# A change to a kernel

A Trainium2 kernel in raw Bass. Each change is traced through the code before it is run; then its result is given, and at the end why.

## The inputs

The reference program's inputs, by name, type and shape:

~~~text
x: float32 [4, 256, 128]
ctx_512: float32 [4, 1601, 64]
L0_attn_Wq: float32 [128, 256]
L0_attn_Wk: float32 [128, 256]
L0_attn_Wv: float32 [128, 256]
L0_attn_Wo: float32 [256, 128]
L0_xattn_Wk: float32 [128, 128]
L0_xattn_bk: float32 [128]
L0_xattn_Wq: float32 [128, 128]
L0_xattn_bq: float32 [128]
L0_xattn_Wv: float32 [128, 128]
L0_xattn_bv: float32 [128]
L0_xattn_Wck: float32 [64, 128]
L0_xattn_bck: float32 [128]
L0_xattn_Wcq: float32 [128, 128]
L0_xattn_bcq: float32 [128]
L0_xattn_Wcv: float32 [64, 128]
L0_xattn_bcv: float32 [128]
L0_xattn_Wp: float32 [128, 128]
L0_xattn_bp: float32 [128]
L0_ffn_gate_W: float32 [8, 128]
L0_ffn_W_gate: float32 [8, 512, 128]
L0_ffn_W_up: float32 [8, 512, 128]
L0_ffn_W_down: float32 [8, 128, 512]
L1_attn_w_qkv: float32 [3072, 128]
L1_attn_w_fproj: float32 [64, 32]
L1_attn_b_fproj: float32 [64]
L1_attn_w_out: float32 [128, 1024]
L1_attn_b_out: float32 [128]
L1_xattn_ln1_g: float32 [128]
L1_xattn_ln1_b: float32 [128]
L1_xattn_ln2_g: float32 [128]
L1_xattn_ln2_b: float32 [128]
L1_xattn_a1_wq: float32 [16, 128, 32]
L1_xattn_a1_wk: float32 [16, 128, 32]
L1_xattn_a1_wv: float32 [16, 128, 32]
L1_xattn_a1_li1_w: float32 [512, 128]
L1_xattn_a1_li1_b: float32 [128]
L1_xattn_a1_lnx_g: float32 [128]
L1_xattn_a1_lnx_b: float32 [128]
L1_xattn_a1_lny_g: float32 [128]
L1_xattn_a1_lny_b: float32 [128]
L1_xattn_a1_ln3_g: float32 [128]
L1_xattn_a1_ln3_b: float32 [128]
L1_xattn_a1_li2_w: float32 [128, 512]
L1_xattn_a1_li2_b: float32 [512]
L1_xattn_a1_li3_w: float32 [512, 128]
L1_xattn_a1_li3_b: float32 [128]
L1_xattn_a2_wq: float32 [16, 128, 32]
L1_xattn_a2_wk: float32 [16, 64, 32]
L1_xattn_a2_wv: float32 [16, 64, 32]
L1_xattn_a2_li1_w: float32 [512, 128]
L1_xattn_a2_li1_b: float32 [128]
L1_xattn_a2_lnx_g: float32 [128]
L1_xattn_a2_lnx_b: float32 [128]
L1_xattn_a2_lny_g: float32 [64]
L1_xattn_a2_lny_b: float32 [64]
L1_xattn_a2_ln3_g: float32 [128]
L1_xattn_a2_ln3_b: float32 [128]
L1_xattn_a2_li2_w: float32 [128, 512]
L1_xattn_a2_li2_b: float32 [512]
L1_xattn_a2_li3_w: float32 [512, 128]
L1_xattn_a2_li3_b: float32 [128]
L1_ffn_centroids: float32 [8, 128]
L1_ffn_ln_g: float32 [8, 128]
L1_ffn_ln_b: float32 [8, 128]
L1_ffn_w1: float32 [8, 512, 128]
L1_ffn_b1: float32 [8, 512]
L1_ffn_w2: float32 [8, 128, 512]
L1_ffn_b2: float32 [8, 128]
~~~

## The kernel

This version passes the check below. Parts that the changes do not touch are left out, as marked.

~~~python
import itertools
from contextlib import ExitStack
import numpy as np
import concourse.bass as bass
from concourse import mybir
F32 = mybir.dt.float32
BF16 = mybir.dt.bfloat16
ALU = mybir.AluOpType
ACT = mybir.ActivationFunctionType
AX = mybir.AxisListType
P = 128
B = 4
N = 256
C = 128
CC = 64
T_CTX = 1601
# ... lines 17 to 19 left out
H = 16
# ... lines 21 to 28 left out
EXP_LN = "natural_log_exp_and_others"
# ... lines 30 to 36 left out
        self.base = CREDIT
    def at(self, n):
        return n + self.base
# ... lines 40 to 43 left out
        self.sems = {}
def columns(widths):
    at, n = {}, 0
    for name, w in widths:
        at[name] = (n, w)
# ... lines 49 to 70 left out
def rounds(eng, end, n, body):
    assert end % n == 0 and end > n
    with eng.Fori(0, end // n) as i:
        for r in range(n):
            body(i * n + r, r)
def stage_setup(nc, k, ctx, d):
    def sb(name, shape, dt=F32):
        return ctx.enter_context(nc.sbuf_tensor(name, shape, dt))
    k.ps = ctx.enter_context(nc.psum_tensor("ps", [P, 8, 512], F32))
# ... lines 80 to 102 left out
        k.sems[name] = Sem(ctx, nc, name)
    sems = k.sems
# ... lines 105 to 118 left out
            f = sems["filled"]
# ... lines 120 to 142 left out
    sems["filled"].passed(16)
def stage_norm(nc, k, src, dst, gain=None, shift=None):
    vec, act = k.sems["vec"], k.sems["act"]
# ... lines 146 to 222 left out
class Scratch:
    def __init__(self, nc, name, D, T, which, exact=False, thin=False):
        self.D, self.T = D, T
# ... lines 226 to 228 left out
        self.R = D * self.spp
# ... lines 230 to 253 left out
        for ps, slot, n, part, rep in self.moves:
            i = tile[:, part:part + 1, :].broadcast_to([P, n, width]) if rep else tile[:, part:part + n, :]
            sp.dma_start(self.ap[ps, bass.ds(row0, P), slot:slot + n, col0:col0 + width], i).then_inc(sem.s, 16)
    def load_pairs(self, sp, sem, dst, s, G, low):
        R, D = self.R, self.D
# ... lines 259 to 267 left out
        for half in range(2):
            at = 64 * half
            sp.dma_start(dst[at:at + low, :, :], v[half][0:low]).then_inc(sem.s, 16)
            sp.dma_start(dst[at + low + 2:at + 2 + R, :, :], v[half][low:R]).then_inc(sem.s, 16)
    def load(self, sp, sem, dst, s, G):
        D, R = self.D, self.R
# ... lines 274 to 280 left out
        for ps in range(self.passes):
            v = self.ap[ps].rearrange("r s t -> (r s) t")[bass.ds(s * (G * R), G * R), :]
            sp.dma_start(dst[0:R, ps, :, :], v.rearrange("(g r) t -> r g t", g=G)).then_inc(sem.s, 16)
class Values:
    def __init__(self, nc, name, D, T):
        self.D, self.T = D, T
        self.DP = max(D, 32)
        self.G = P // self.DP
# ... lines 289 to 294 left out
LAG = 2
def stage_project(nc, k, name, heads, values):
    mm, read, act, vec, pool = (k.sems[n] for n in ("mm", "read", "act", "vec", "pool"))
# ... lines 298 to 303 left out
    before = []
# ... lines 305 to 307 left out
    if values:
        vsrc, vw, vbias, vals = values
        D, DP = vals.D, vals.DP
    with ExitStack() as ctx:
# ... lines 312 to 321 left out
        with nc.Block() as block:
# ... lines 323 to 333 left out
            def _(a):
                for u in range(U + LAG):
# ... lines 336 to 343 left out
                    if u >= LAG:
                        w_ = u - LAG
                        a.wait_ge(pool.s, pool.at(w_ + 1))
                        a.activation(part[:, w_ % RING, 1, :], rest[:, w_ % RING, :], ACT.Copy).then_inc(act.s, 1)
            @block.vector
            def _(v):
                for u in range(U + LAG):
# ... lines 351 to 354 left out
                    if u >= LAG:
                        w_ = u - LAG
                        v.wait_ge(act.s, act.at(seconds(w_, U)))
                        v.tensor_tensor(part[:, w_ % RING, 2, :], rest[:, w_ % RING, :], part[:, w_ % RING, 1, :],
                                        ALU.subtract).then_inc(vec.s, 1)
                for t in range(NV):
# ... lines 361 to 366 left out
                    else:
                        v.tensor_tensor(o, i, vbias.rearrange("p (h d) -> p h d", d=D), ALU.add).then_inc(read.s, 1)
# ... lines 369 to 399 left out
def stage_attention(nc, k, name, T, scale, mask, qs, ks, vals, out):
# ... lines 401 to 403 left out
    passes, R, G, DP = qs.passes, qs.R, vals.G, vals.DP
    paired = cross and passes == 1 and R == 48
    SR = 64 if fp32 else 32 if paired else 96
    NSH = 1 if fp32 else 2
    RS = R if fp32 or paired else SR
    KR = R + NSH
    GC = G // 2 if paired else G
    ident = k.ident if fp32 else k.identb
    NS = BH // G
    KT = KT_CTX if cross else 2
    NBUF = 4
    CW = 401
    if cross:
        slots = [(qt, g, 1, c) for g in range(G) for qt in range(2) for c in range(4)]
        if paired:
# ... lines 419 to 423 left out
        slots = [(qt, g, 2, 0) for qt in range(2) for g in range(0, G, 2)]
    groups = [[kt] for kt in range(KT)] if G == 4 else [[0, 1]]
    NG = len(groups)
    folded = DP > vals.D
# ... lines 428 to 445 stand in the diff
            return ctx.enter_context(nc.sbuf_tensor(name + "_" + n, shape, dtype))
        TOP = 64 + KR if paired else SR + NSH
        qb = sb("qb", [TOP, NBUF, passes, GC, N], dt)
        kflat = sb("kb", [TOP, NBUF * passes * GC * T], dt)
        kb = kflat[:, :].rearrange("p (n a g t) -> p n a g t", n=NBUF, a=passes, g=GC)
        qz = sb("qz", [TOP, NBUF, GC, N], dt) if paired else None
# ... lines 452 to 457 left out
        sums = sb("sums", [P, 2, 2 * N])
# ... lines 459 to 472 left out
        with nc.Block() as block:
            @block.sync
            def _(sp):
                def load_qk(s, buf):
                    if paired:
                        qs.load_pairs(sp, ops[buf], qz[:, buf, :, :], s, G, SR)
                        ks.load_pairs(sp, ops[buf], kb[:, buf, 0, :, :], s, G, SR)
                        qs.load_pairs(sp, ops[buf], qb[:, buf, 0, :, :], s, G, SR)
                        return
                    for dst, scr in ((qb, qs), (kb, ks)):
                        scr.load(sp, ops[buf], dst[:, buf, :, :, :], s, G)
                def load_values(s, vb):
                    v = vals.ap[bass.ds(s, 1), :, :].rearrange("s t c -> (s t) c")
                    n = (KT - 1) * P if cross else T
                    sp.dma_start(vs[:, vb, 0:n // P, :],
                                 v[0:n, :].rearrange("(k p) c -> p k c", p=P)).then_inc(arrived[vb].s, 16)
                    if cross:
                        sp.dma_start(vs[0:TAIL, vb, KT - 1, :], v[n:T, :]).then_inc(arrived[vb].s, 16)
                def load(s, buf, more=NBUF):
                    sp.wait_ge(probs_used.s, s * NG + probs_used.base)
                    if more > 2:
# ... lines 494 to 505 stand in the diff
            @block.tensor
            def _(pe):
                def score_slot(s, buf, j):
                    if j == 0:
                        pe.wait_ge(ops[buf].s, (s - buf) * (16 * NDMA // NBUF) + (16 * NDMA + ops[buf].base))
                    pe.wait_ge(scores_read.s, (s * NSL + (j - 1)) + scores_read.base)
                    if slots[j] is None:
                        spread_denominators(s, (buf + 1) % 2, buf * NSL + j)
                        return
                    qt, g0, ng, c = slots[j]
                    bank = k.ps[:, (buf * NSL + j) % 2, :]
# ... lines 517 to 541 left out
                def transposed_scores(s, buf, grp):
                    ring = (buf * NG + grp) % 2
                    if grp == 0:
                        pe.wait_ge(shift_in.s, (s + 1) + shift_in.base)
                    pe.wait_ge(exp_done.s, (s * NG + (grp - 1)) + exp_done.base)
# ... lines 547 to 565 left out
                def weigh(s, buf, grp, between=()):
                    ring = (buf * NG + grp) % 2
                    pe.wait_ge(exp_done.s, (s * NG + (grp + 1)) + exp_done.base)
                    if grp == 0:
                        pe.wait_ge(out_read.s, s + out_read.base)
                        pe.wait_ge(arrived[buf % 2].s,
                                   (s - buf % 2) * (8 * NVD) + (16 * NVD + arrived[buf % 2].base))
                    if mask == "after":
                        pe.wait_ge(masked.s, (s * NG + (grp + 1)) + masked.base)
                    for kt in groups[grp]:
                        rows = tile_rows(kt)
                        last = kt == KT - 1
                        for ones in (False,) if folded else (False, True):
                            for g in range(G):
# ... lines 580 to 583 left out
                                if ones or mask != "after":
                                    ins = pe.matmul(o[:, q0:N], w, pr, start=(kt == 0 and not ones), stop=last,
                                                    skip_group_check=True)
# ... lines 587 to 589 left out
                                if kt == 1:
                                    ins = pe.matmul(o[:, 0:P], w, pr[:, 0:P], start=False, stop=last,
                                                    skip_group_check=True)
# ... lines 593 to 595 left out
                    ins.then_inc(probs_used.s, 1)
                def spread_denominators(m, par, index):
                    pe.wait_ge(out_read.s, (m - 2) + out_read.base)
                    pe.matmul(k.ps[:, index % 2, 0:N], k.spread[:, :], sums[:, par, 0:N],
                              start=True, stop=True).then_inc(scores.s, 1)
                def last_denominators(s):
                    index = NS * NSL + (s - (NS - 2))
                    pe.wait_ge(scores_read.s, index - 1 + scores_read.base)
                    spread_denominators(s + 2, (s - 1) % 2, index)
                def step(s, buf, more=NBUF):
                    for grp in range(NG):
                        here = range(grp * NSL // NG, (grp + 1) * NSL // NG) if more > 1 else ()
                        n = len(here)
                        a_, b_ = (n, n) if NG == 1 else (max(0, n - 2), max(0, n - 1)) if cross else ((n + 1) // 2,) * 2
                        ahead, middle, beside = here[0:a_], here[a_:b_], here[b_:]
                        if NG == 1 and more > 0:
                            shift_rows(s + 1, buf + 1)
                        for j in ahead:
                            score_slot(s + 2, (buf + 2) % NBUF, j)
                        if grp < NG - 1:
                            transposed_scores(s, buf, grp + 1)
                        elif more > 0:
                            transposed_scores(s + 1, (buf + 1) % NBUF, 0)
                        for j in middle:
                            score_slot(s + 2, (buf + 2) % NBUF, j)
                        if NG > 1 and grp == 0 and more > 0:
                            shift_rows(s + 1, buf + 1)
# ... lines 623 to 630 stand in the diff
                shift_rows(0, 0)
                transposed_scores(0, 0, 0)
                rounds(pe, NS - NBUF, NBUF, step)
                for r in range(NBUF):
                    step(NS - NBUF + r, r, more=NBUF - 1 - r)
                if folded:
# ... lines 637 to 651 stand in the diff
                        if cross:
                            i, o = bank[:, 0:CW], mxp[:, qt * G + g0, c:c + 1]
                        else:
                            n = P if mask == "causal" and qt == 0 else N
# ... lines 656 to 663 stand in the diff
                        v.tensor_reduce(mx[:, buf % 2, :], mxp[:, :, :], AX.X, ALU.max).then_inc(vec.s, 1)
                        v.wait_ge(vec.s, s * VI + (1 + vec.base))
                    if fp32:
                        v.tensor_scalar(high, mx[:, buf % 2, :], -1.0, None, ALU.mult).then_inc(negmax.s, 1)
                    else:
                        v.tensor_scalar(high, mx[:, buf % 2, :], -1.0, None, ALU.mult).then_inc(vec.s, 1)
# ... lines 670 to 703 stand in the diff
                for r in range(NBUF):
                    both(NS - NBUF + r, r, more=(r < NBUF - 3))
            @block.scalar
            def _(a):
                def shift(s, buf):
                    a.wait_ge(shift_t.s, (s + 1) + shift_t.base)
                    for g in range(0, G, 2):
                        to = (qb[32 * g + SR:32 * g + SR + NSH, buf, 0, :, :] if paired
                              else qb[SR:SR + NSH, buf, 0, g:g + 2, :])
# ... lines 713 to 719 stand in the diff
                        n = G * P if mask == "causal" and grp == 1 else len(groups[grp]) * G * N
                        a.wait_ge(st_ready.s, (s * NG + (grp + 1)) + st_ready.base)
                        a.wait_ge(probs_used.s, (s * NG + (grp - 1)) + probs_used.base)
                        banks = k.ps[:, 2 + 2 * ring:4 + 2 * ring, :].rearrange("p a b -> p (a b)")
                        a.activation(prob[0:rows, ring, 0:n], banks[0:rows, 0:n], ACT.Exp,
# ... lines 725 to 746 stand in the diff
                    g_.memset(ones_of_k(64 + SR), ONES).then_inc(filled.s, 1)
                if RS == R and not paired:
                    g_.memset(kb[SR:SR + NSH, :, 0, :, :] if fp32 else ones_of_k(SR), 1.0 if fp32 else ONES).then_inc(
                        filled.s, 1)
                g_.wait_ge(filled.s, filled.at(NF))
                def masks(s, buf):
                    keep = k.keep_kq[:, :].unsqueeze(1).broadcast_to([P, G, P])
                    for kt in range(2):
                        ring = (buf * NG + kt) % 2
                        g_.wait_ge(exp_done.s, (s * NG + (kt + 1)) + exp_done.base)
                        g_.wait_ge(probs_used.s, (s * NG + (kt - 1)) + probs_used.base)
                        i = prob[:, ring, :].rearrange("p (g n) -> p g n", g=G)
# ... lines 759 to 765 stand in the diff
                    if mask == "after" and more:
                        masks(s + 1, (buf + 1) % NBUF)
                    divide(s, buf)
                if mask == "after":
                    masks(0, 0)
                rounds(g_, NS - NBUF, NBUF, both)
                for r in range(NBUF):
# ... lines 773 to 779 stand in the diff
def stage_long(nc, k, name, scale, qs, ks, vals, spare, out):
    NS, G, KT, NBUF, SLOTS, EARLY = BH // 4, 4, KT_CTX, 4, 16, 6
    SR, KR, LOADS = 32, 50, 36
    (scores, scores_read, negmax, shift_t, shift_in, st_ready, exp_done, probs_used, out_read, spread_t, logged, inverted,
     divided, vec, filled, vfilled, widened) = (k.sems[n] for n in (
         "scores", "scores_read", "negmax", "shift_t", "shift_in", "st_ready", "exp_done", "probs_used", "out_read", "mm2",
         "act", "inverted", "divided", "vec", "filled", "vfilled", "pool"))
# ... lines 787 to 801 left out
    with ExitStack() as ctx:
        def sb(n, shape, dtype=F32):
            return ctx.enter_context(nc.sbuf_tensor(name + "_" + n, shape, dtype))
        qb = sb("qb", [64 + KR, NBUF, 2, N], BF16)
        qz = sb("qz", [64 + KR, NBUF, 2, N], BF16)
        kflat = sb("kb", [64 + KR, NBUF * 2 * T_CTX], BF16)
        kb = kflat[:, :].rearrange("p (n g t) -> p n g t", n=NBUF, g=2)
# ... lines 809 to 813 left out
        sums = sb("sums", [P, 2, N])
# ... lines 815 to 818 left out
        with nc.Block() as block:
# ... lines 820 to 836 left out
            def _(g_):
                for r in (SR, 64 + SR):
                    g_.memset(qz[r:r + 2, 0, :, :], 0.0).then_inc(filled.s, 1)
                g_.memset(kflat[64 + SR:64 + SR + 2, 0:2 * T_CTX].bitcast(F32), ONES).then_inc(filled.s, 1)
                g_.wait_ge(filled.s, filled.at(3))
                g_.memset(vs[:, :, :, :], 1.0).then_inc(filled.s, 1)
                g_.wait_ge(filled.s, filled.at(4))
                def widen(s):
                    b, j = divmod(s, 4)
                    if s > 1:
                        g_.wait_ge(probs_used.s, probs_used.at((s - 1) * KT))
# ... lines 848 to 853 left out
                for r in (SR, 64 + SR):
                    g_.memset(qz[r:r + 2, 1:NBUF, :, :], 0.0).then_inc(filled.s, 1)
                g_.memset(kflat[64 + SR:64 + SR + 2, 2 * T_CTX:].bitcast(F32), ONES).then_inc(filled.s, 1)
                g_.wait_ge(filled.s, filled.at(7))
                for s in range(NS):
                    if s + 1 < NS:
                        widen(s + 1)
                    g_.wait_ge(inverted.s, inverted.at(s + 1))
                    g_.tensor_tensor(out[:, s * N:(s + 1) * N], sums[:, s % 2, :], inv[:, s % 2, :],
                                     ALU.mult).then_inc(divided.s, 1)
            @block.tensor
            def _(pe):
                def free(unit):
# ... lines 867 to 871 left out
                    elif kind == "shift":
                        pe.wait_ge(shift_in.s, shift_in.at(2 * n + 2))
                    else:
                        pe.wait_ge(logged.s, logged.at(n + 1))
                def plain_scores(i):
                    s, j = divmod(i, SLOTS)
                    gg, qt, c = j // 8, j // 4 % 2, j % 4
                    if i == SLOTS:
                        pe.wait_ge(filled.s, filled.at(7))
                        pe.wait_ge(vfilled.s, vfilled.at(2))
                    if j == 0:
                        pe.wait_ge(ops[s % NBUF].s, ops[s % NBUF].at(16 * LOADS * (s // NBUF + 1)))
                    if i > 1:
                        pe.wait_ge(scores_read.s, scores_read.at(i - 1))
# ... lines 886 to 900 left out
                def transposed_scores(n):
                    s, t = divmod(n, KT)
                    rows = tile_rows(t)
                    if t == 0:
                        pe.wait_ge(shift_in.s, shift_in.at(2 * s + 2))
# ... lines 906 to 915 left out
                def weigh(n):
# ... lines 917 to 919 left out
                    if t == 0:
                        pe.wait_ge(out_read.s, out_read.at(s))
# ... lines 922 to 926 left out
                    ins.then_inc(probs_used.s, 1)
                def denominators(s):
                    unit = ("spread", s, 0)
                    free(unit)
                    pe.wait_ge(out_read.s, out_read.at(s + 1))
                    pe.matmul(k.ps[:, bank(unit), 0:N], k.spread[:, :], sums[:, s % 2, :],
                              start=True, stop=True).then_inc(spread_t.s, 1)
                pe.wait_ge(filled.s, filled.at(3))
                pe.wait_ge(vfilled.s, vfilled.at(1))
# ... lines 936 to 977 left out
            def _(a):
# ... lines 979 to 986 left out
                def exponent(n, h):
# ... lines 988 to 991 left out
                    a.activation(prob[0:rows, n % 3, h, :], k.ps[0:rows, bank(("part", n, h)), :], ACT.Exp,
                                 scale=scale).then_inc(exp_done.s, 1)
                def results(s):
                    a.wait_ge(probs_used.s, probs_used.at((s + 1) * KT))
                    if s > 1:
                        a.wait_ge(divided.s, divided.at(s - 1))
                    a.activation(sums[:, s % 2, :], k.ps[:, 6, 0:N], ACT.Copy).then_inc(out_read.s, 1)
                def invert(s):
                    a.wait_ge(spread_t.s, spread_t.at(s + 1))
                    a.activation(lg[:, s % 2, :], k.ps[:, bank(("spread", s, 0)), 0:N], ACT.Ln).then_inc(logged.s, 1)
                    a.wait_ge(logged.s, logged.at(s + 1))
                    a.activation(inv[:, s % 2, :], lg[:, s % 2, :], ACT.Exp, scale=-1.0).then_inc(inverted.s, 1)
# ... lines 1004 to 1020 left out
    mm2, vec = k.sems["mm2"], k.sems["vec"]
# ... lines 1022 to 1050 left out
def stage_project_rotary(nc, k, w1, wf, q, kk, vv, spare):
    mm, mm2, act, vec, turn, pool = (k.sems[n] for n in ("mm", "mm2", "act", "vec", "read", "pool"))
# ... lines 1053 to 1058 left out
    with ExitStack() as ctx:
# ... lines 1060 to 1078 left out
        with nc.Block() as block:
# ... lines 1080 to 1131 left out
            def _(a):
                for n, (t, half) in enumerate(vunits):
                    a.wait_ge(mm2.s, mm2.at(n + 1))
                    a.activation(vv[:, t, half * 512:(half + 1) * 512], k.ps[:, 4 + n % 4, :],
                                 ACT.Copy).then_inc(act.s, 1)
# ... lines 1137 to 1142 left out
def stage_wide(nc, k, name, scale, q, kk, vv, spare, out):
    NS, D = B * 8, 64
    (scores, scores_read, negmax, shift_t, shift_in, st_ready, exp_done, probs_used, sums_used, out_read, logged, inverted,
     divided, added, vec) = (k.sems[n] for n in (
         "scores", "scores_read", "negmax", "shift_t", "shift_in", "st_ready", "exp_done", "probs_used", "mm2", "out_read",
         "act", "inverted", "divided", "pool", "vec"))
    with ExitStack() as ctx:
        def sb(n, shape, dtype=F32):
            return ctx.enter_context(nc.sbuf_tensor(name + "_" + n, shape, dtype))
# ... lines 1152 to 1158 stand in the diff
        inv = spare[:, 0:2 * N].rearrange("p (n c) -> p n c", n=2)
        def head(h):
            return slice(D * h, D * h + D)
        def at(s):
            return s // 8, s % 8
        with nc.Block() as block:
# ... lines 1165 to 1168 left out
            def _(v):
                v.memset(onesb[:, :], 1.0)
# ... lines 1171 to 1173 left out
        with nc.Block() as block:
            @block.tensor
            def _(pe):
                def plain_scores(s):
                    b, j = at(s)
                    if s > 0:
                        pe.wait_ge(scores_read.s, scores_read.at(2 * s))
# ... lines 1181 to 1186 left out
                def shift_rows(s):
                    pe.wait_ge(negmax.s, negmax.at(s + 1))
                    pe.wait_ge(shift_in.s, shift_in.at(s))
                    for qt in range(2):
                        for h in range(2):
                            ins = pe.matmul(k.ps[head(h), 7, qt * P:(qt + 1) * P], negm[:, s % 2, 2 * h + qt, :],
                                            k.identb[:, :], start=True, stop=True)
                    ins.then_inc(shift_t.s, 1)
                def transposed_scores(s):
                    b, j = at(s)
                    if s > 1:
                        pe.wait_ge(exp_done.s, exp_done.at(s - 1))
                    pe.wait_ge(shift_in.s, shift_in.at(s + 1))
                    for t in range(2):
# ... lines 1201 to 1210 stand in the diff
                    pe.wait_ge(exp_done.s, exp_done.at(s + 1))
                    pe.wait_ge(out_read.s, out_read.at(s))
                    for t in range(2):
                        for h in range(2):
                            ins = pe.matmul(k.ps[head(h), 6, 0:N], vv[:, 2 * b + t, j * P + h * D:j * P + (h + 1) * D],
                                            prob[:, s % 3, h, t, :], start=(t == 0), stop=(t == 1), skip_group_check=True)
                    ins.then_inc(probs_used.s, 1)
                    pe.wait_ge(added.s, added.at(s + 1))
                    for h in range(2):
                        ins = pe.matmul(k.ps[head(h), 6, N:2 * N], k.ones[:, 0:D], both[:, s % 2, h, :],
                                        start=False, stop=True, skip_group_check=True)
# ... lines 1222 to 1232 left out
            def _(v):
                for s in range(NS):
                    for h in range(2):
                        v.wait_ge(scores.s, scores.at(2 * s + h + 1))
                        v.tensor_reduce(mx[:, s % 2, 2 * h:2 * h + 2], k.ps[:, h, :].rearrange("p (q n) -> p q n", q=2),
                                        AX.X, ALU.max).then_inc(scores_read.s, 1)
                    v.wait_ge(scores_read.s, scores_read.at(2 * s + 2))
# ... lines 1240 to 1247 left out
            def _(a):
                def exponent(s):
                    a.wait_ge(st_ready.s, st_ready.at(s + 1))
                    if s > 2:
                        a.wait_ge(probs_used.s, probs_used.at(s - 2))
                        a.wait_ge(added.s, added.at(s - 2))
                    b0 = 2 + s % 2 * 2
                    a.activation(prob[:, s % 3, :, :, :].rearrange("p h t n -> p (h t n)"),
                                 k.ps[:, b0:b0 + 2, :].rearrange("p a b -> p (a b)"), ACT.Exp,
                                 scale=scale).then_inc(exp_done.s, 1)
                def shift(s):
# ... lines 1259 to 1265 stand in the diff
                        a.wait_ge(divided.s, divided.at(s - 1))
                    a.activation(sums[:, s % 2, N:2 * N], k.ps[:, 6, N:2 * N], ACT.Ln).then_inc(logged.s, 1)
                    a.activation(sums[:, s % 2, 0:N], k.ps[:, 6, 0:N], ACT.Copy).then_inc(out_read.s, 1)
                    a.wait_ge(logged.s, logged.at(s + 1))
                    a.activation(inv[:, s % 2, :], sums[:, s % 2, N:2 * N], ACT.Exp, scale=-1.0).then_inc(inverted.s, 1)
# ... lines 1271 to 1278 left out
            def _(g_):
# ... lines 1280 to 1285 left out
                def divide(s):
                    g_.wait_ge(inverted.s, inverted.at(s + 1))
                    g_.wait_ge(out_read.s, out_read.at(s + 1))
                    g_.tensor_tensor(out[:, s * N:(s + 1) * N], sums[:, s % 2, 0:N], inv[:, s % 2, :],
                                     ALU.mult).then_inc(divided.s, 1)
# ... lines 1291 to 1299 left out
def stage_project_resident(nc, k, units, vsrc, vw, vv):
    mm, act, vec = (k.sems[n] for n in ("mm", "act", "vec"))
# ... lines 1302 to 1305 left out
    with nc.Block() as block:
# ... lines 1307 to 1322 left out
        def _(a):
            for u in range(0, len(jobs), 2):
                a.wait_ge(mm.s, mm.at(u + 1))
                a.activation(place(u), k.ps[:, u % 8, :], ACT.Copy).then_inc(act.s, 1)
# ... lines 1327 to 1334 left out
def stage_narrow(nc, k, name, scale, q, kk, vv, out):
    NS, G, D = B * 4, 4, 32
    (scores, scores_read, negmax, shift_t, shift_in, st_ready, exp_done, probs_used, out_read, logged, inverted, divided,
     masked, vec) = (k.sems[n] for n in (
         "scores", "scores_read", "negmax", "shift_t", "shift_in", "st_ready", "exp_done", "probs_used", "out_read", "act",
         "inverted", "divided", "masked", "vec"))
    with ExitStack() as ctx:
        def sb(n, shape, dtype=F32):
            return ctx.enter_context(nc.sbuf_tensor(name + "_" + n, shape, dtype))
# ... lines 1344 to 1350 stand in the diff
        inv = sb("inv", [P, 2, N])
        def head(g):
            return slice(D * g, D * g + D)
        with nc.Block() as block:
            @block.gpsimd
# ... lines 1356 to 1358 left out
            def _(v):
                v.memset(onesb[:, :], 1.0)
            @block.scalar
            def _(a):
                a.preload_act_table_set(EXP_LN)
        with nc.Block() as block:
            @block.tensor
            def _(pe):
                def plain_scores(s, pair):
                    b, j = divmod(s, 4)
                    if s > 0 or pair > 0:
                        pe.wait_ge(scores_read.s, scores_read.at(2 * s + pair))
                    for qt in range(2):
                        for h in range(2):
                            g = 2 * pair + h
                            ins = pe.matmul(k.ps[:, h, qt * N:(qt + 1) * N], q[head(g), j, b * N + qt * P:b * N + (qt + 1) * P],
                                            kk[head(g), j, b * N:(b + 1) * N], start=True, stop=True)
                    ins.then_inc(scores.s, 1)
                def shift_rows(s):
                    pe.wait_ge(negmax.s, negmax.at(s + 1))
                    pe.wait_ge(shift_in.s, shift_in.at(s))
                    for qt in range(2):
                        for g in range(G):
                            ins = pe.matmul(k.ps[head(g), 7, qt * P:(qt + 1) * P], negm[:, s % 2, qt, g, :],
                                            k.identb[:, :], start=True, stop=True)
                    ins.then_inc(shift_t.s, 1)
                def transposed_scores(s):
                    b, j = divmod(s, 4)
                    pe.wait_ge(exp_done.s, exp_done.at(s))
                    pe.wait_ge(shift_in.s, shift_in.at(s + 1))
# ... lines 1389 to 1398 stand in the diff
                    pe.wait_ge(masked.s, masked.at(2 * s + 2))
                    pe.wait_ge(out_read.s, out_read.at(s))
                    for t in range(2):
                        for g in range(G):
                            w = vv[:, 2 * b + t, j * P + g * D:j * P + (g + 1) * D]
                            ins = pe.matmul(k.ps[head(g), 6, t * P:(t + 1) * P], w, pm[:, s % 2, t, g, :],
                                            start=(t == 0), stop=(t == 0), skip_group_check=True)
                    for g in range(G):
                        w = vv[:, 2 * b + 1, j * P + g * D:j * P + (g + 1) * D]
                        ins = pe.matmul(k.ps[head(g), 6, 0:P], w, prob[:, s % 2, g, 1, 0:P], start=False, stop=True,
                                        skip_group_check=True)
# ... lines 1410 to 1413 left out
                    ins.then_inc(probs_used.s, 1)
# ... lines 1415 to 1426 left out
            def _(v):
                def maxima(s, pair):
                    v.wait_ge(scores.s, scores.at(2 * s + pair + 1))
                    v.tensor_reduce(mx[:, s % 2, 2 * pair:2 * pair + 2, :],
                                    k.ps[:, 0:2, :].rearrange("p h (q n) -> p h q n", q=2), AX.X,
                                    ALU.max).then_inc(scores_read.s, 1)
                def split(s):
                    v.wait_ge(scores_read.s, scores_read.at(2 * s + 2))
# ... lines 1435 to 1442 left out
                def masks(s):
                    keep = k.keep_kq[:, :].unsqueeze(1).broadcast_to([P, G, P])
                    v.wait_ge(exp_done.s, exp_done.at(s + 1))
                    if s > 1:
                        v.wait_ge(probs_used.s, probs_used.at(s - 1))
                    for t in range(2):
                        v.tensor_tensor(pm[:, s % 2, t, :, :], prob[:, s % 2, :, t, t * P:(t + 1) * P], keep,
                                        ALU.mult).then_inc(masked.s, 1)
                def divide(s):
                    v.wait_ge(inverted.s, inverted.at(s + 1))
                    v.wait_ge(out_read.s, out_read.at(s + 1))
                    v.tensor_tensor(out[:, s * N:(s + 1) * N], sums[:, s % 2, 0:N], inv[:, s % 2, :],
                                    ALU.mult).then_inc(divided.s, 1)
                for s in range(-3, NS):
# ... lines 1457 to 1462 left out
                    if s + 3 < NS:
                        maxima(s + 3, 1)
# ... lines 1465 to 1467 left out
            def _(a):
                def exponent(s):
                    a.wait_ge(st_ready.s, st_ready.at(s + 1))
                    if s > 1:
                        a.wait_ge(probs_used.s, probs_used.at(s - 1))
                    a.activation(prob[:, s % 2, :, :, :].rearrange("p g t n -> p g (t n)"), k.ps[:, 2:6, :], ACT.Exp,
                                 scale=scale).then_inc(exp_done.s, 1)
                def shift(s):
# ... lines 1476 to 1482 stand in the diff
                        a.wait_ge(divided.s, divided.at(s - 1))
                    a.activation(sums[:, s % 2, N:2 * N], k.ps[:, 6, N:2 * N], ACT.Ln).then_inc(logged.s, 1)
                    a.activation(sums[:, s % 2, 0:N], k.ps[:, 6, 0:N], ACT.Copy).then_inc(out_read.s, 1)
                    a.wait_ge(logged.s, logged.at(s + 1))
                    a.activation(inv[:, s % 2, :], sums[:, s % 2, N:2 * N], ACT.Exp, scale=-1.0).then_inc(inverted.s, 1)
# ... lines 1488 to 1494 left out
    for s_, n_ in ((scores, 2 * NS), (scores_read, 2 * NS), (negmax, NS), (shift_t, NS), (shift_in, NS), (st_ready, NS),
# ... lines 1496 to 1521 left out
        self.index = {slot: n for n, slot in enumerate(self.reads)}
# ... lines 1523 to 1531 left out
class ContextRows:
    def __init__(self, nc, k, ctx, ctx_rows, cT):
        def sb(n, shape, dtype=F32):
            return ctx.enter_context(nc.sbuf_tensor("c1_" + n, shape, dtype))
        self.k, self.source, self.cT = k, ctx_rows, cT
        self.loaded, self.cleared, self.turned, self.kept, self.vec, self.act = (
            k.sems[n] for n in ("rows_in", "rows_cleared", "rows_turned", "rows_kept", "rows_vec", "rows_act"))
# ... lines 1539 to 1553 left out
    def moments(self, v, n):
        b, step = divmod(n, 6)
# ... lines 1556 to 1574 left out
    def roots(self, a):
        a.wait_ge(self.vec.s, self.vec.at(6 * B))
        a.activation(self.lg[:, :, :], self.var[:, :, :], ACT.Ln, bias=self.k.eps[:, 0:1]).then_inc(self.act.s, 1)
        a.wait_ge(self.act.s, self.act.at(1))
        a.activation(self.rs[:, :, :], self.lg[:, :, :], ACT.Exp, scale=-0.5).then_inc(self.act.s, 1)
    def scaled(self, v, n):
# ... lines 1581 to 1583 left out
        v.tensor_tensor(self.both[:, b % 2, :, half * CC:(half + 1) * CC], self.rows[:, b, :, :],
                        self.rs[:, b, :].unsqueeze(2).broadcast_to([P, KT_CTX, CC]), ALU.mult).then_inc(self.vec.s, 1)
# ... lines 1586 to 1606 left out
def stage_cross(nc, k, name, scale, cT, wk, wv, srcT, wq, q, qh, ql, both, out):
    NS = B * 4
    G = 4
    W = KT_CTX * P
    turns = Turns(NS, KT_CTX)
    (scores, scores_read, made, taken, negmax, st_ready, exp_done, probs_used, out_read, logged, inverted, divided,
     split, vec, added, asked, copied, parted, stored, first, first_read) = (k.sems[n] for n in (
# ... lines 1614 to 1632 left out
    with ExitStack() as ctx:
        def sb(n, shape, dtype=F32):
            return ctx.enter_context(nc.sbuf_tensor(name + "_" + n, shape, dtype))
# ... lines 1636 to 1638 left out
        kb = sb("kb", [96, 2, G, T_CTX], BF16)
        qb = sb("qb", [96, 2, G, N], BF16)
        vs = sb("vs", [P, 3, KT_CTX, P])
        prob = sb("prob", [P, 3, G, 512])
        onesb = sb("onesb", [P, P], BF16)
        shiftT = sb("shiftT", [P, 2, 2 * N], BF16)
# ... lines 1645 to 1647 left out
        sums = k.xT[:, :].rearrange("p (n c) -> p n c", n=2)
# ... lines 1649 to 1660 left out
        with nc.Block() as block:
            @block.tensor
            def _(pe):
# ... lines 1664 to 1709 left out
                def transposed_scores(s, p):
# ... lines 1711 to 1717 left out
                    for t in ts:
                        rows = tile_rows(t)
                        for g in range(G):
                            r = slice(32 * g, 32 * g + 32)
                            pe.matmul(k.ps[0:rows, 2 + g, (t % 2) * N:(t % 2 + 1) * N],
                                      k32[r, s % 4, t * P:t * P + rows], q[r, part(s), cols], start=(t == ts[0]), stop=False,
                                      skip_group_check=True)
# ... lines 1725 to 1837 left out
            def _(a):
                def exponent(s, p):
# ... lines 1840 to 1848 left out
                    a.activation(prob[0:rows, n % 3, :, 0:w], k.ps[0:rows, 2:6, 0:w], ACT.Exp,
                                 scale=scale).then_inc(exp_done.s, 1)
# ... lines 1851 to 1977 left out
def stage_context(nc, k, name, wk, wv, kbias, vbias, scratch, vals, cT, pitch):
    D, HD = scratch.D, H * scratch.D
# ... lines 1980 to 1989 left out
    kmm, vmm, act, vec, pool, read = (k.sems[n] for n in ("mm", "mm2", "act", "vec", "pool", "read"))
# ... lines 1991 to 1993 left out
        def sb(n, shape, dtype=F32):
            return ctx.enter_context(nc.sbuf_tensor(name + "_" + n, shape, dtype))
# ... lines 1996 to 2080 left out
    mm, vec = k.sems["mm"], k.sems["vec"]
# ... lines 2082 to 2095 left out
    mm, vec, act = k.sems["mm"], k.sems["vec"], k.sems["act"]
    REST = SINK_ITERS - 1
    with ExitStack() as ctx:
        def sb(n, shape):
            return ctx.enter_context(nc.sbuf_tensor("sink_" + n, shape, F32))
# ... lines 2101 to 2180 left out
    vec = k.sems["vec"]
    with ExitStack() as ctx:
        def sb(n, shape):
            return ctx.enter_context(nc.sbuf_tensor(name + "_" + n, shape, F32))
# ... lines 2185 to 2216 left out
    mm, mm2, read, act, vec = (k.sems[n] for n in ("mm", "mm2", "read", "act", "vec"))
# ... lines 2218 to 2227 left out
        def sb(n, shape, dtype=F32):
            return ctx.enter_context(nc.sbuf_tensor(name + "_" + n, shape, dtype))
# ... lines 2230 to 2382 left out
    mm, mm2, act, vec = (k.sems[n] for n in ("mm", "mm2", "act", "vec"))
# ... lines 2384 to 2431 left out
    vec, act = k.sems["vec"], k.sems["act"]
# ... lines 2433 to 2689 left out
~~~

## The check

Each version is built for the chip and then run in the instruction-level simulator with its race detector on. The run must end, and the outputs must be finite and agree with the reference within bounds. A version can fail by a data race, a semaphore race, a deadlock, NaN or inf, wrong values, a read of memory that it has not written, or a refusal by the build. The simulator fills memory that was never written with NaN and refuses most reads of bytes that still belong to an earlier tile.

## Change 1, to the kernel above

~~~diff
--- before.py
+++ after.py
@@ -428,18 +428,17 @@
     if folded:
         slots.insert((len(slots) + 1) // NG - 1, None)
     NSL = len(slots)
-    PIECES = 2 if NSL == 2 else 4
     (scores, scores_read, negmax, shift_t, shift_in, st_ready, exp_done, probs_used, out_read,
-     masked, vec, filled, divided, inverted) = (k.sems[n] for n in (
+     masked, vec, filled, divided, inverted, logged) = (k.sems[n] for n in (
          "scores", "scores_read", "negmax", "shift_t", "shift_in", "st_ready", "exp_done", "probs_used",
-         "out_read", "masked", "vec", "filled", "divided", "inverted"))
+         "out_read", "masked", "vec", "filled", "divided", "inverted", "act"))
     ops = [k.sems["ops%d" % n] for n in range(NBUF)]
     arrived = [k.sems["values%d" % n] for n in range(2)]
     NDMA = 12 if paired else qs.loads + ks.loads
     NVD = 2 if cross else 1
     VI = cross + (not fp32)
-    NF = (3 if paired else 2 if RS > R else 1) + folded
-    NVF = 1 if paired else 3 if RS > R else 0
+    NF = (3 if paired else 2 * NBUF if RS > R else 1) + folded
+    NVF = 1 if paired else 2 * NBUF + 1 if RS > R else 0
     vfilled = k.sems["vfilled"]
     with ExitStack() as ctx:
         def sb(n, shape, dtype=F32):
@@ -494,12 +493,15 @@
                         load_qk(s + 3, (buf + 3) % NBUF)
                     if more > 0:
                         load_values(s + 1, (buf + 1) % 2)
+                for r in range(3):
+                    if RS > R:
+                        sp.wait_ge(filled.s, filled.at(folded + 2 * r + 2))
+                        sp.wait_ge(vfilled.s, vfilled.at(2 * r + 3))
+                    load_qk(r, r)
+                load_values(0, 0)
                 if RS > R:
                     sp.wait_ge(filled.s, filled.at(NF))
                     sp.wait_ge(vfilled.s, vfilled.at(NVF))
-                for r in range(3):
-                    load_qk(r, r)
-                load_values(0, 0)
                 rounds(sp, NS - NBUF, NBUF, load)
                 for r in range(NBUF):
                     load(NS - NBUF + r, r, more=NBUF - 1 - r)
@@ -623,8 +625,8 @@
                         weigh(s, buf, grp, beside)
                         if folded and grp == 0 and more <= 1:
                             last_denominators(NS - 1 - more)
-                pe.wait_ge(filled.s, filled.at(NF))
-                pe.wait_ge(vfilled.s, vfilled.at(NVF))
+                pe.wait_ge(filled.s, filled.at(folded + 2))
+                pe.wait_ge(vfilled.s, vfilled.at(3))
                 for r in range(2):
                     for j in range(NSL):
                         score_slot(r, r, j)
@@ -637,15 +639,13 @@
                     last_denominators(NS)
             @block.vector
             def _(v):
-                def maxima(s, buf, between=None):
+                def maxima(s, buf):
                     v.wait_ge(negmax.s, (s - 1) + negmax.base)
-                    held = 0
                     for j, slot in enumerate(slots):
                         v.wait_ge(scores.s, (s * NSL + (j + 1)) + scores.base)
                         bank = k.ps[:, (buf * NSL + j) % 2, :]
                         if slot is None:
                             v.tensor_copy(sums[:, (buf + 1) % 2, N:2 * N], bank[:, 0:N]).then_inc(scores_read.s, 1)
-                            held = j + 1
                             v.wait_ge(scores_read.s, (s * NSL + (j + 1)) + scores_read.base)
                             continue
                         qt, g0, ng, c = slot
@@ -656,8 +656,6 @@
                             i = bank[:, 0:ng * n].rearrange("p (g n) -> p g n", g=ng)
                             o = mx[:, buf % 2, qt * G + g0:qt * G + g0 + ng]
                         v.tensor_reduce(o, i, AX.X, ALU.max).then_inc(scores_read.s, 1)
-                        if between and held <= j < PIECES + held and (held or not folded):
-                            between(j - held)
                     v.wait_ge(scores_read.s, (s + 1) * NSL + scores_read.base)
                     high = negm[:, buf % 2, :, 0]
                     if cross:
@@ -670,34 +668,20 @@
                         v.wait_ge(vec.s, s * VI + (VI + vec.base))
                         v.scalar_tensor_tensor(out=negm[:, buf % 2, :, 1], in0=mx[:, buf % 2, :], scalar=-1.0, in1=high,
                                                op0=ALU.mult, op1=ALU.subtract).then_inc(negmax.s, 1)
-                    for piece in range(NSL - held, PIECES):
-                        if between:
-                            between(piece)
-                def invert(s, buf, piece):
-                    if piece == 0 and not folded:
-                        v.wait_ge(out_read.s, (s + 1) + out_read.base)
-                    w_ = N // PIECES
-                    d_ = sums[:, buf % 2, N + piece * w_:N + (piece + 1) * w_]
-                    ins = v.reciprocal(d_, d_)
-                    if piece == PIECES - 1:
-                        ins.then_inc(inverted.s, 1)
                 def both(s, buf, more=True):
                     if more:
-                        maxima(s + 3, (buf + 3) % NBUF, lambda piece: invert(s, buf, piece))
+                        maxima(s + 3, (buf + 3) % NBUF)
                     else:
                         if folded:
                             index = NS * NSL + (buf - (NBUF - 3))
                             v.wait_ge(scores.s, index + 1 + scores.base)
                             v.tensor_copy(sums[:, buf % 2, N:2 * N],
                                           k.ps[:, index % 2, 0:N]).then_inc(scores_read.s, 1)
-                            v.wait_ge(scores_read.s, index + 1 + scores_read.base)
-                        for piece in range(PIECES):
-                            invert(s, buf, piece)
                 if RS > R:
-                    for r in (32, 64):
-                        v.memset(kb[r:r + 32, :, :, :, :], 0.0).then_inc(vfilled.s, 1)
-                if RS > R or paired:
                     v.memset(ones_of_k(SR), ONES).then_inc(vfilled.s, 1)
+                    for buf in range(NBUF):
+                        for r in (32, 64):
+                            v.memset(kb[r:r + 32, buf, :, :, :], 0.0).then_inc(vfilled.s, 1)
                 for r in range(3):
                     maxima(r, r)
                 rounds(v, NS - NBUF, NBUF, both)
@@ -713,7 +697,13 @@
                         ins = a.activation(to.rearrange("p g n -> p (g n)"),
                                            k.ps[16 * g:16 * g + NSH, 7, 0:2 * N], ACT.Copy)
                     ins.then_inc(shift_in.s, 1)
-                def step(s, buf, more=True):
+                def invert(s, buf, copied):
+                    a.wait_ge(scores_read.s, copied + scores_read.base)
+                    d_ = sums[:, buf % 2, N:2 * N]
+                    a.activation(d_, d_, ACT.Ln).then_inc(logged.s, 1)
+                    a.wait_ge(logged.s, (s + 2) + logged.base)
+                    a.activation(d_, d_, ACT.Exp, scale=-1.0).then_inc(inverted.s, 1)
+                def step(s, buf, copied, more=True):
                     for grp in range(NG):
                         ring = (buf * NG + grp) % 2
                         rows = tile_rows(groups[grp][-1])
@@ -725,22 +715,29 @@
                                      scale=scale).then_inc(exp_done.s, 1)
                         if grp == min(1, NG - 1) and more:
                             shift(s + 1, (buf + 1) % NBUF)
+                    invert(s - 1, buf + 1, copied)
                     a.wait_ge(divided.s, (s - 1) + divided.base)
                     a.wait_ge(probs_used.s, (s + 1) * NG + probs_used.base)
                     n = N if folded else 2 * N
                     a.activation(sums[:, buf % 2, 0:n], k.ps[:, 6, 0:n], ACT.Copy).then_inc(out_read.s, 1)
+                a.preload_act_table_set(EXP_LN)
+                a.wait_ge(filled.s, filled.at(1))
                 shift(0, 0)
-                rounds(a, NS - NBUF, NBUF, step)
+                rounds(a, NS - NBUF, NBUF, lambda s, buf: step(s, buf, s * NSL + (2 * NSL + 2)))
                 for r in range(NBUF):
-                    step(NS - NBUF + r, r, more=(r < NBUF - 1))
+                    g = NS - NBUF + r - 1
+                    step(g + 1, r, (g + 3) * NSL + 2 if g + 3 < NS else NS * NSL + (g - (NS - 3)) + 1, more=(r < NBUF - 1))
+                invert(NS - 1, NS - 1, NS * NSL + 3)
             @block.gpsimd
             def _(g_):
                 if folded:
-                    g_.memset(sums[:, :, 0:N], 0.0).then_inc(filled.s, 1)
+                    g_.memset(sums[:, :, :], 1.0).then_inc(filled.s, 1)
                     g_.wait_ge(filled.s, filled.at(1))
                 if RS > R:
-                    for r in (32, 64):
-                        g_.memset(qb[r:r + 32, :, :, :, :], 0.0).then_inc(filled.s, 1)
+                    for buf in range(NBUF):
+                        for r in (32, 64):
+                            g_.memset(qb[r:r + 32, buf, :, :, :], 0.0).then_inc(filled.s, 1)
+                        g_.wait_ge(filled.s, filled.at(folded + 2 * buf + 2))
                 if paired:
                     for r in (SR, 64 + SR):
                         g_.memset(qz[r:r + NSH, :, :, :], 0.0).then_inc(filled.s, 1)
@@ -759,7 +756,7 @@
                         g_.tensor_tensor(pm[:, ring, kt, :, :], i[:, :, kt * P:(kt + 1) * P], keep,
                                          ALU.mult).then_inc(masked.s, 1)
                 def divide(s, buf):
-                    g_.wait_ge(inverted.s, (s + 1) + inverted.base)
+                    g_.wait_ge(inverted.s, (s + 2) + inverted.base)
                     g_.tensor_tensor(out[:, bass.ds(s * N, N)], sums[:, buf % 2, 0:N], sums[:, buf % 2, N:2 * N],
                                      ALU.mult).then_inc(divided.s, 1)
                 def both(s, buf, more=True):
@@ -773,7 +770,7 @@
                     both(NS - NBUF + r, r, more=(r < NBUF - 1))
     for s_, n_ in [(scores, NS * NSL + 3 * folded), (scores_read, NS * NSL + 3 * folded), (negmax, NS),
                    (shift_t, NS), (shift_in, NS), (st_ready, NS * NG), (exp_done, NS * NG),
-                   (probs_used, NS * NG), (out_read, NS), (divided, NS), (inverted, NS),
+                   (probs_used, NS * NG), (out_read, NS), (divided, NS), (inverted, NS + 1), (logged, NS + 1),
                    (masked, NS * NG if mask == "after" else 0), (vec, VI * NS), (filled, NF), (vfilled, NVF)] \
             + [(o, NS // NBUF * 16 * NDMA) for o in ops] + [(o, NS // 2 * 16 * NVD) for o in arrived]:
         s_.passed(n_)
@@ -1152,7 +1149,7 @@
         prob = spare[:, 2 * N:14 * N].rearrange("p (s h t n) -> p s h t n", s=3, h=2, t=2)
         both = spare[:, 14 * N:18 * N].rearrange("p (s h n) -> p s h n", s=2, h=2)
         onesb = sb("onesb", [P, P], BF16)
-        shiftT = sb("shiftT", [P, 2, N], BF16)
+        shiftT = sb("shiftT", [P, 2, 2 * N], BF16)
         negm = sb("negm", [P, 2, 4, D], BF16)
         mx = sb("mx", [P, 2, 4])
         sums = k.xT[:, :].rearrange("p (n c) -> p n c", n=2)
@@ -1201,10 +1198,10 @@
                         for h in range(2):
                             pe.matmul(k.ps[:, 2 + s % 2 * 2 + h, t * N:(t + 1) * N],
                                       kk[head(h), j, b * N + t * P:b * N + (t + 1) * P], q[head(h), j, b * N:(b + 1) * N],
-                                      start=True, stop=False)
-                        for h in range(2):
-                            ins = pe.matmul(k.ps[:, 2 + s % 2 * 2 + h, t * N:(t + 1) * N], onesb[head(h), :],
-                                            shiftT[head(h), s % 2, :], start=False, stop=True)
+                                      start=(t == 0), stop=False, skip_group_check=True)
+                    for h in range(2):
+                        ins = pe.matmul(k.ps[:, 2 + s % 2 * 2 + h, :], onesb[head(h), :], shiftT[head(h), s % 2, :],
+                                        start=False, stop=True, skip_group_check=True)
                     ins.then_inc(st_ready.s, 1)
                 def weigh(s):
                     b, j = at(s)
@@ -1259,7 +1256,8 @@
                     a.wait_ge(shift_t.s, shift_t.at(s + 1))
                     if s > 1:
                         a.wait_ge(st_ready.s, st_ready.at(s - 1))
-                    a.activation(shiftT[:, s % 2, :], k.ps[:, 7, 0:N], ACT.Copy).then_inc(shift_in.s, 1)
+                    a.activation(shiftT[:, s % 2, :].rearrange("p (t n) -> p t n", t=2),
+                                 k.ps[:, 7, 0:N].unsqueeze(1).broadcast_to([P, 2, N]), ACT.Copy).then_inc(shift_in.s, 1)
                 def results(s):
                     a.wait_ge(sums_used.s, sums_used.at(s + 1))
                     if s > 1:
@@ -1344,7 +1342,7 @@
         prob = sb("prob", [P, 2, G, 2, N])
         pm = sb("pm", [P, 2, 2, G, P])
         onesb = sb("onesb", [P, P], BF16)
-        shiftT = sb("shiftT", [P, 2, N], BF16)
+        shiftT = sb("shiftT", [P, 2, 2 * N], BF16)
         negm = sb("negm", [P, 2, 2, G, D], BF16)
         mx = sb("mx", [P, 2, G, 2])
         sums = sb("sums", [P, 2, 2 * N])
@@ -1389,10 +1387,10 @@
                     for t in range(2):
                         for g in range(G):
                             pe.matmul(k.ps[:, 2 + g, t * N:(t + 1) * N], kk[head(g), j, b * N + t * P:b * N + (t + 1) * P],
-                                      q[head(g), j, b * N:(b + 1) * N], start=True, stop=False)
-                        for g in range(G):
-                            ins = pe.matmul(k.ps[:, 2 + g, t * N:(t + 1) * N], onesb[D * g:D * g + 2, :],
-                                            shiftT[D * g:D * g + 2, s % 2, :], start=False, stop=True)
+                                      q[head(g), j, b * N:(b + 1) * N], start=(t == 0), stop=False, skip_group_check=True)
+                    for g in range(G):
+                        ins = pe.matmul(k.ps[:, 2 + g, :], onesb[D * g:D * g + 2, :], shiftT[D * g:D * g + 2, s % 2, :],
+                                        start=False, stop=True, skip_group_check=True)
                     ins.then_inc(st_ready.s, 1)
                 def weigh(s):
                     b, j = divmod(s, 4)
@@ -1476,7 +1474,8 @@
                     a.wait_ge(shift_t.s, shift_t.at(s + 1))
                     if s > 1:
                         a.wait_ge(st_ready.s, st_ready.at(s - 1))
-                    a.activation(shiftT[:, s % 2, :], k.ps[:, 7, 0:N], ACT.Copy).then_inc(shift_in.s, 1)
+                    a.activation(shiftT[:, s % 2, :].rearrange("p (t n) -> p t n", t=2),
+                                 k.ps[:, 7, 0:N].unsqueeze(1).broadcast_to([P, 2, N]), ACT.Copy).then_inc(shift_in.s, 1)
                 def results(s):
                     a.wait_ge(probs_used.s, probs_used.at(s + 1))
                     if s > 1:
~~~

### Trace

1. Hunks in order.
 - Attention constants: `PIECES` goes, `logged` (the `act` semaphore) arrives, and `NF` and `NVF` grow to per-buffer counts.
 - Sync: each early load waits for its own buffer's fills.
 - Tensor: the opening waits become `folded + 2` and `3`.
 - Vector: reciprocal pieces go, and the fills become per buffer with the ones first.
 - Scalar: `invert` by Ln and Exp in place on `sums[:, ., N:2N]`, a table preload, a wait on `filled`.
 - Pool: `sums` filled with 1.0 over its whole width, `qb` filled per buffer, `divide` waits for `s + 2`.
 - Totals: `inverted` and `logged` pass `NS + 1`.
 - `stage_wide` and `stage_narrow`: `shiftT` doubles to 2N, one 512-column shift matmul per bank, `start=(t == 0)`.

2. Which variants does the new attention code serve? For RS > R and folded, `NF` = 9 and `NVF` = 9. Vector increments `vfilled` 1 + 4*2 = 9 times. Pool increments `filled` 1 + 4*2 = 9 times. Both totals agree.
 With `paired`, Vector no longer increments `vfilled` at all and `vfilled.at(3)` would never be met. With fp32 the same wait would hang. With no fold, the last `copied` values exceed what Vector gives. The calls are left out. `stage_long` has SR 32 and 50 rows, which is the paired shape, and `stage_wide` and `stage_narrow` take D = 64 and 32. A printed call into the broken variants does not exist, so this remains a residual risk, not a finding.

3. Per-buffer fills. Sync at r = 0 waits `filled.at(3)` and `vfilled.at(3)`; at r = 2, `filled.at(7)` and `vfilled.at(7)`.
 Pool: 1 for `sums`, then two memsets and `g_.wait_ge(filled.s, filled.at(folded + 2 * buf + 2))`, so 3, 5, 7, 9 each mean that the whole buffer is done. Vector: ones is 1, buffer 0 gives 2 and 3, buffer 2 gives 6 and 7. Vector is strict FIFO by the Trainium skill's TensorE page, and one engine makes all these increments. Buffer 3 is first loaded inside `load`, after the waits for 9 and 9. Tensor reaches buffer r through `ops[buf]`, whose DMA was issued after these waits. The ones rows start at SR = 96, outside rows 32 to 95. Closed.

4. Who computes which denominator? For score set m, `spread_denominators(m, (buf + 1) % 2, ...)` waits `out_read` for m - 2, so it spreads results of step m - 3, whose parity is (m + 1) % 2. Vector copies that into the same parity's upper half.
 Scalar in step s calls `invert(s - 1, buf + 1, copied)` with copied = (s + 2)*NSL + 2. Set s + 2 carries step s - 1, and the None slot is at `(len + 1) // NG - 1`. With G = 4 and T = 256: 4 slots, NG = 2, index 1, so count +2 is exact.
 First trip: s = 0 gives `invert(-1, 1)`, waiting 2*NSL + 2, and reads parity 1, which set 2 filled. Middle: s = 5 waits 7*NSL + 2 for step 4, parity 0. Both match.

5. Tail with NS = 16. r = 0: g = 11, 14 < 16, 14*NSL + 2. r = 1: g = 12, 15*NSL + 2. r = 2: g = 13, 16*NSL + 1. r = 3: g = 14, +2. The closing call is `invert(15, 15, NS*NSL + 3)`.
 Tensor: `last_denominators(14)` has index NS*NSL + 0 and spreads step 13; then 15 spreads step 14 and 16 spreads step 15. Vector's else branch at buf 1, 2, 3 copies indices 0, 1, 2 into parities 1, 0, 1. Every number meets its mate, and `scores_read` ends at NS*NSL + 3.

6. Can Scalar's new wait deadlock? Step s waits for set s + 2's None slot. Tensor issues it in group 0 of step s, beside `weigh`, which needs `exp_done` s*NG + 1 and `out_read` s. The spread needs `out_read` >= s, given by results(s - 1) in the previous Scalar step. The exponentials of step s precede `invert` in Scalar order, and they wait only on st_ready and probs_used.
 Vector's `maxima` no longer waits for anything inverted. Pool's `masks(s + 1)` stands before `divide(s)`; it needs exponentials of step s + 1, which Scalar issues before `invert(s)`. results(s + 1) needs `divided` >= s, meaning divide(s - 1), already reachable. In the tail, `last_denominators(14)` comes after group 0's `weigh`, needing `out_read` 14 from step 13. No cycle appears.

7. Counts: `invert(-1)` raises `logged` and `inverted` to 1, `invert(s)` to s + 2. The wait `(s + 2) + logged.base` gives 1 first and NS + 1 last. `divide` waits `(s + 2)`. Totals passed are NS + 1. Good.

8. Is an overwrite of `sums[:, p, N:2N]` ordered? Vector's copy for step s needs the spread, hence `out_read` >= s + 1. results(s) had waited `divided` >= s - 1, so divide(s - 2) read its data. For s = 1 that wait is trivial, but `invert(-1)` stands ahead of results(0) in Scalar's queue, strict FIFO, so `out_read` 2 covers it. Between Ln and Exp on the same bytes `a.wait_ge(logged.s, ...)` stands, which the Vector page's warning on same-engine reads calls for. The lower half: results(s + 2) waits `divided` s + 1, and that follows the spread through `inverted`.

9. First values. Sets 0 to 2 spread `sums` before any result. `g_.memset(sums[:, :, :], 1.0)` writes them, and Tensor waits `filled.at(folded + 2)`. The dummy Ln takes a spread of ones. `k.spread`'s values are left out; real denominators pass the same matrix to an inverse in the passing version, so a zero column would already give inf there. Real denominators are positive, so Ln then Exp(-x) gives the reciprocal, as `stage_long` does with its `inv`. Copy, Exp and Ln fit `EXP_LN`.

10. `stage_wide` PSUM. For s = 0 bank 2: t = 0 with start clears the bank's bits and writes columns 0 to 255; t = 1 without start finds clear bits in 256 to 511 and overwrites. The shift matmul then adds over 512 columns, one 2 KiB bank. The PSUM page says exactly this of first_mm. Each bank belongs to one h, so row tiles do not share a bank. `stage_narrow` is the same with bank 2 + g, K = 2 rows at 32g.

11. `shiftT` operands: 2 x 512 bf16 is 2 KiB per partition, 1 KiB more. The Scalar write has shape [P, 2, N]; its PSUM source repeats 256 columns by a zero step within bank 7, a legal read. Both halves are written before `shift_in`, and reuse still waits `st_ready.at(s - 1)`.

12. Weighing: no fault follows for the RS > R folded form or for the wide and narrow stages. The riskiest new access is Scalar's in-place inverse of `sums`, closed by the `scores_read` wait with matching counts and by `logged`. The remaining risk is an unseen call with `paired`, fp32 or unfolded shapes, which would hang. A pass is the forecast.

Verdict before the run: it passes the check (chance of passing: 82 in 100).

### Result

The version deadlocked.

~~~text
DeadlockException: Deadlock detected!
simulate(): machine quiescent with 9 timeline(s) still parked — deadlock:
  Core 0: PE waits for PL, PL waits for ACT, ACT waits for PE.
  The program has branches, so an instruction said to be still to come may never run.
  Core 0: PE is stuck at I-621 (EventSemaphore, just before kernel.py:529): filled (Sem101) is 34 and must be >= 35. PL I-3819 (Memset, kernel.py:734) would add 1, but comes 70 instructions after I-24706, where PL is stuck; 31 more instructions would add to it.
  Core 0: PL is stuck at I-24706 (FusedRegOps, just before kernel.py:760): inverted (Sem137) is 16 and must be >= 18. ACT I-1510 (Activation, kernel.py:705) would add 1, but comes 16 instructions after I-1471, where ACT is stuck; 97 more instructions would add to it.
  Core 0: ACT is stuck at I-1471 (Activation, kernel.py:697): shift_t (Sem112) is 16 and must be >= 17. PE I-675 (Matmult, kernel.py:541) would add 1, but comes 46 instructions after I-621, where PE is stuck; 223 more instructions would add to it.
  Core 0: DVE is stuck at I-1265 (TensorReduce, kernel.py:658): scores (Sem109) is 16 and must be >= 17. PE I-630 (Matmult, kernel.py:532) would add 1, but comes 9 instructions after I-621, where PE is stuck; 901 more instructions would add to it.
  Core 0: SP is stuck at I-24670 (FusedRegOp
~~~

## Trying a fix

Step 2 named this hang for shapes outside RS > R. PE waits `filled.at(folded + 2)`, 35; the 34 reached fits `NF = 2`, folded with neither `RS > R` nor `paired`. `vfilled.at(3)` fails likewise against `NVF = 0`; `paired` lost its Vector fill. Counts must follow the shape.

~~~diff
--- before.py
+++ after.py
@@ -626,6 +626,6 @@
                         if folded and grp == 0 and more <= 1:
                             last_denominators(NS - 1 - more)
-                pe.wait_ge(filled.s, filled.at(folded + 2))
-                pe.wait_ge(vfilled.s, vfilled.at(3))
+                pe.wait_ge(filled.s, filled.at(folded + 2 if RS > R else NF))
+                pe.wait_ge(vfilled.s, vfilled.at(3 if RS > R else NVF))
                 for r in range(2):
                     for j in range(NSL):
@@ -678,6 +678,7 @@
                             v.tensor_copy(sums[:, buf % 2, N:2 * N],
                                           k.ps[:, index % 2, 0:N]).then_inc(scores_read.s, 1)
+                if RS > R or paired:
+                    v.memset(ones_of_k(SR), ONES).then_inc(vfilled.s, 1)
                 if RS > R:
-                    v.memset(ones_of_k(SR), ONES).then_inc(vfilled.s, 1)
                     for buf in range(NBUF):
                         for r in (32, 64):
~~~

Outside `RS > R` Tensor now waits for exactly `NF` and `NVF`, which Pool and Vector reach, as in the passing version; inside it the early start stays. The ones fill serves `paired` again and no total changes. An unfolded call would still fail at `invert`, but the message places another folded call next, at line 734. A later stage behind this first stop remains the main risk. Chance of passing: 84 in 100.

The patched version passed the check.

The run confirms that these opening waits can be met; the patched version was not run on a chip. The patch cures the fault and keeps the early start under `RS > R`. No run tested the `paired` fill or the `vfilled` wait alone. "Step 2 named this hang" is too wide: step 2 named `vfilled.at(3)`, not `filled`. Unfolded calls would still need mending in `invert`, whose closing wait asks for `NS * NSL + 3`.

## Why change 1 failed

The rule comes from the code: a semaphore wait must not need an increment that can come only after the wait is met. Here, counted from the stage's base, that means no more than the stage itself adds. The message shows the ring: the next increment of `filled` stands behind Pool's wait for `inverted`, which needs Scalar, and Scalar waits for `shift_t` from PE. Before the change PE waited for `NF` and `NVF`, which follow the shape, so each wait matched the fills made. A chip would hang too: the Trainium skill's page on debugging hangs lists an unsatisfiable set of semaphore waits as a cause.

The trace in hindsight. Step 2 went wrong. It saw that `vfilled.at(3)` would hang in the paired and fp32 forms, then set this aside with "A printed call into the broken variants does not exist". That assumed only one form runs, though the calls are left out. The diff itself keeps `else 1` in `NF` and `else 0` in `NVF`, and the printed kernel keeps the Pool fill under `if RS == R and not paired:`. Setting `folded + 2` against `NF` = 1 + `folded` shows the shortfall in one line, yet step 2 never tested `filled` there.

Step 3 counted only `NF` = 9, and step 9 quoted `filled.at(folded + 2)` as closing a read without asking whether it could be met. Step 6's "No cycle appears" holds only once PE has passed its opening waits. Step 12 rests its forecast on the same assumption as step 2.

Of step 2's other worries, the patched version gives `paired` its Vector fill back, and the unfolded one stays in its lines. Since the run ends, an unfolded form is evidently not called.

To carry over. When a wait on a whole-stage total such as `NF` becomes a wait on a fixed early count, evaluate that count against the total in every branch of the total's own expression. A branch that yields less than the count is a hang in every call that takes it, unless work that does not depend on the wait adds the rest.
